# A change to a kernel

A Trainium2 kernel in raw Bass. Each change is traced through the code before it is run; then its result is given, and at the end why.

## The inputs

From the reference program:

~~~python
kernel_name = 'mk_prb_d1_jaxref_r8_73f4d4'
~~~

The reference program's inputs, by name, type and shape:

~~~text
L0_attn_hidden_states: float32 [32, 256, 128]
L0_attn_ln1_g: float32 [128]
L0_attn_ln1_b: float32 [128]
L0_attn_ln2_g: float32 [128]
L0_attn_ln2_b: float32 [128]
L0_attn_q_U: float32 [128, 16, 48]
L0_attn_q_V: float32 [16, 48, 8]
L0_attn_q_b: float32 [16, 8]
L0_attn_k_U: float32 [128, 16, 48]
L0_attn_k_V: float32 [16, 48, 8]
L0_attn_k_b: float32 [16, 8]
L0_attn_v_U: float32 [128, 16, 48]
L0_attn_v_V: float32 [16, 48, 8]
L0_attn_v_b: float32 [16, 8]
L0_attn_out_U: float32 [128, 96]
L0_attn_out_V: float32 [96, 128]
L0_attn_out_b: float32 [128]
L0_attn_fc1_U: float32 [128, 64]
L0_attn_fc1_V: float32 [64, 512]
L0_attn_fc1_b: float32 [512]
L0_attn_fc2_U: float32 [512, 64]
L0_attn_fc2_V: float32 [64, 128]
L0_attn_fc2_b: float32 [128]
L0_ffn_Wr: float32 [128, 9]
L0_ffn_Wg: float32 [9, 128, 352]
L0_ffn_Wu: float32 [9, 128, 352]
L0_ffn_Wd: float32 [9, 352, 128]
~~~

## The kernel

This version passes the check below. Parts that the changes do not touch are left out, as marked.

~~~python
from collections import namedtuple
from contextlib import ExitStack
import concourse.bass as bass
from concourse import mybir
F32 = mybir.dt.float32
F32R = mybir.dt.float32r
BF16 = mybir.dt.bfloat16
I32 = mybir.dt.int32
U32 = mybir.dt.uint32
ALU = mybir.AluOpType
ACT = mybir.ActivationFunctionType
AX = mybir.AxisListType
ds = bass.ds
P = 128
SEQ = 256
CHUNK = 512
TPC = CHUNK // P
# ... lines 18 to 24 stand in the diff
FF_CHUNKS = ((0, 128), (128, 128), (256, 96))
# ... lines 26 to 29 left out
def at(half, d):
    return Step(2 * half + d, d % 2, half + d // 2)
def layer_kernel(nc, x_in, w, out):
    tokens = x_in.shape[0] * x_in.shape[1]
    tiles = tokens // P
    chunks = tokens // CHUNK
# ... lines 36 to 41 left out
    xn_dram = nc.dram_tensor("xn_scratch", [tokens, P], F32, kind="Internal").ap()
# ... lines 43 to 49 stand in the diff
    with whole:
        ident = keep("ident", [P, P])
# ... lines 52 to 54 left out
        wo = keep("wo", [P, P])
        w1 = keep("w1", [P, HID])
# ... lines 57 to 72 stand in the diff
        experts(nc, locals())
        mlp_and_combine(nc, locals())
class Scope:
    def __init__(self, nc, stack, prefix):
        self.nc, self.stack, self.prefix = nc, stack, prefix
    def sb(self, name, shape, dtype=F32):
        return self.stack.enter_context(self.nc.sbuf_tensor(f"{self.prefix}_{name}", shape, dtype))
    def two(self, name, shape, dtype=F32):
        return [self.sb(f"{name}{k}", shape, dtype) for k in range(2)]
    def ps(self, name, shape):
        return self.stack.enter_context(self.nc.psum_tensor(f"{self.prefix}_{name}", shape, F32))
    def sem(self, name):
        return self.stack.enter_context(self.nc.semaphore(f"{self.prefix}_{name}"))
    def two_sems(self, name):
        return [self.sem(f"{name}{k}") for k in range(2)]
def prepare(nc, env):
    w = env["w"]
    tiles, chunks, slot_tiles, slots = env["tiles"], env["chunks"], env["slot_tiles"], env["slots"]
    ident, wq, wk, wv, wo = env["ident"], env["wq"], env["wk"], env["wv"], env["wo"]
    w1, w2, w_gate_up, w_down = env["w1"], env["w2"], env["w_gate_up"], env["w_down"]
    q_bias, k_bias, v_bias, mlp_bias = env["q_bias"], env["k_bias"], env["v_bias"], env["mlp_bias"]
    out_bias, fc2_bias = env["out_bias"], env["fc2_bias"]
    mix, slot_of, tile_expert = env["mix"], env["slot_of"], env["tile_expert"]
# ... lines 96 to 98 left out
    half = cols // 2
    with ExitStack() as stack:
# ... lines 101 to 111 left out
        v_b = s.sb("v_b", [P, P])
        zeros = s.sb("zeros", [P, 1024])
        ones = s.sb("ones", [P, P])
        before = s.sb("before", [P, P])
# ... lines 116 to 125 left out
        mean, var, tmp = s.sb("mean", [P, tiles]), s.sb("var", [P, tiles]), s.sb("tmp", [P, tiles])
        rstd, rstd2, std2 = s.sb("rstd", [P, tiles]), s.sb("rstd2", [P, tiles]), s.sb("std2", [P, tiles])
        xn = s.two("xn", [P, TPC, P])
# ... lines 129 to 138 left out
        run_tiles, end_a, end_b, base = (s.sb(n, [P, EXPERTS]) for n in ("run_tiles", "end_a", "end_b", "base"))
# ... lines 140 to 142 left out
        XL = 4
        x_loaded = [s.sem(f"x_loaded{k}") for k in range(XL)]
        bank = [s.ps(f"bank{k}", [P, 512]) for k in range(8)]
        small_loaded, diag_loaded, experts_loaded = s.sem("small_loaded"), s.sem("diag_loaded"), s.sem("experts_loaded")
        zero_filled = s.sem("zero_filled")
        const_ready, diag_cleared = s.sem("const_ready"), s.sem("diag_cleared")
        fold_pe, fold_act = s.sem("fold_pe"), s.sem("fold_act")
        stats_done, var_ready, pow_done = s.sem("stats_done"), s.sem("var_ready"), s.sem("pow_done")
        ln_step = s.sem("ln_step")
        xn_ready, xnr_ready, xt_turned, xt_ready = s.sem("xn_ready"), s.sem("xnr_ready"), s.sem("xt_turned"), s.sem("xt_ready")
# ... lines 153 to 159 stand in the diff
            @block.sync
            def _(sp):
                n = tiles // XL
                for k in range(XL):
                    sp.dma_start(x_all[:, k * n:(k + 1) * n, :], env["x_tiles"][:, k * n:(k + 1) * n, :]).then_inc(x_loaded[k], 16)
                sp.wait_ge(const_ready, N_CONST)
                rows = slots * P // (P * 1024)
# ... lines 167 to 207 left out
            def _(act):
                small = [0]
                def load(dst, src, columns=False):
                    act.dma_start(dst, src, allow_slow_non_contiguous=columns).then_inc(small_loaded, 16)
                    small[0] += 16
# ... lines 213 to 222 left out
                for dst, name in ((q_b, "q_b"), (k_b, "k_b")):
                    by_lane = w[name].rearrange("(g i) (e o) -> i e g o", i=LANES, o=1)
                    for i in range(LANES):
# ... lines 226 to 234 stand in the diff
                load(fc1_v[:], w["fc1_V"])
                load(fc2_u[:], w["fc2_U"].rearrange("(c p) r -> p c r", p=P))
# ... lines 237 to 356 left out
            def _(dve):
# ... lines 358 to 365 left out
                def step(ins):
                    steps[0] += 1
                    ins.then_inc(ln_step, 1)
                    dve.wait_ge(ln_step, steps[0])
# ... lines 370 to 411 left out
                dve.wait_ge(fold_pe, 13)
# ... lines 413 to 420 stand in the diff
                    ins.then_inc(route, 1)
# ... lines 422 to 424 left out
                left = logits
# ... lines 426 to 461 left out
                for k in range(2):
                    part = work[:].rearrange("p t e -> p (t e)")[:, k * half:(k + 1) * half]
# ... lines 464 to 474 left out
def attention(nc, env):
# ... lines 476 to 496 stand in the diff
        neg_max = [s.sb(f"neg_max{b}", [HEADS, SEQ], F32R) for b in range(2)]
        probs = s.sb("probs", [P, PT, CHUNK])
        ctx_t = s.sb("ctx_t", [P, GROUPS * SEQ])
# ... lines 500 to 511 stand in the diff
        q_split, k_split, v_ready = s.sem("q_split"), s.sem("k_split"), s.sem("v_ready")
        stack_free, stacked = s.sem("stack_free"), s.two_sems("stacked")
# ... lines 514 to 524 stand in the diff
        unit = 0
        for slot, n in zip(range(7, 24), (1, 2, 1, 2, 1, 2, 1, 2, 1, 1, 2, 1, 1, 2, 1, 1, 2)):
# ... lines 527 to 529 left out
        last_chunk = chunks - 1
        with nc.Block() as block:
            @block.sync
            def _(sp):
                def load_xt(c):
                    sp.dma_start(xt[c.parity][:], env["xt_dram"][ds(c.index * P, P), :]).then_inc(xt_loaded[c.parity], 16)
                def load_xn(c):
                    sp.dma_start(xn[c.parity][:], env["xn_tiles"][:, ds(c.index * TPC, TPC), :]).then_inc(xn_loaded[c.parity], 16)
                def stack_parts(c):
                    sp.wait_ge(q_split, c.index + 1)
# ... lines 540 to 582 stand in the diff
                stack_parts(at(0, 1))
# ... lines 584 to 587 left out
                    step(half, 2)
# ... lines 589 to 628 stand in the diff
                    pe.wait_ge(xt_loaded[c.parity], 16 * (c.turn + 1))
                    pe.wait_ge(free, n) if n is not None else None
                    pe.matmul(free_ps[bank][:], wq[:], xt[c.parity][:], start=True, stop=True).then_inc(q_done, 1)
                def project_k(c, bank, free, n):
                    pe.wait_ge(free, n) if n is not None else None
                    pe.matmul(free_ps[bank][:], wk[:], xt[c.parity][:], start=True, stop=True).then_inc(k_done, 1)
                def project_v(c, bank, free, n):
                    pe.wait_ge(free, n)
                    for t in range(TPC):
                        last = pe.matmul(free_ps[bank][:, t * P:(t + 1) * P], xt[c.parity][:, t * P:(t + 1) * P], wv[:], start=True, stop=True)
                    last.then_inc(v_done, 1)
# ... lines 640 to 706 stand in the diff
                    pe.wait_ge(free, n)
# ... lines 708 to 722 left out
                def project_out(seq, bank, free, n):
                    pe.wait_ge(ctx_turned_ready, seq + 1)
                    pe.wait_ge(free, n)
                    for t in range(2):
                        last = pe.matmul(free_ps[bank][:, t * P:(t + 1) * P], ctx_turned[:, t * P:(t + 1) * P], wo[:], start=True, stop=True)
                    last.then_inc(out_done, 1)
                def step(half, d):
                    p, nxt, far = at(half, d), at(half, d + 1), at(half, d + 2)
                    x = p.index
                    first, last = (isinstance(x, int) and x == k for k in (0, last_chunk))
                    two_left = isinstance(x, int) and x >= last_chunk - 1
                    before, here = 2 * x - 1, 2 * x
                    for slot in range(2 * UNITS):
                        score_unit(p, slot)
                        if slot == 0:
                            if first:
# ... lines 739 to 745 stand in the diff
                                project_v(nxt, 1, k_split, 2)
                            else:
                                project_v(nxt, 1, ctx_turned_ready, before)
# ... lines 749 to 766 stand in the diff
                                turn_max(nxt, 0, 0, max_copied, 2)
# ... lines 768 to 779 stand in the diff
                                context_back(here, 1, 0, max_copied, 2 * x + 3)
                        if slot == 19 and not two_left:
# ... lines 782 to 789 stand in the diff
                                context_again(here, 1, q_split, x + 3)
                        if slot == 23:
                            if two_left:
                                project_out(here, 0, ctx_ready, 2 * here + 2)
                            else:
                                project_out(here, 0, k_split, x + 3)
# ... lines 796 to 809 stand in the diff
# ... lines 810 to 818 left out
                end = 2 * chunks - 1
# ... lines 820 to 824 left out
            def _(act):
# ... lines 826 to 844 left out
                def copy_turned(seq, bank):
# ... lines 846 to 848 left out
                    act.copy(ctx_turned[:], free_ps[bank][:, 0:SEQ]).then_inc(ctx_turned_ready, 1)
                def step(half, d):
                    p, far = at(half, d), at(half, d + 2)
                    x = p.index
                    first = isinstance(x, int) and x == 0
# ... lines 854 to 864 stand in the diff
                        if slot == 20 and not two_left:
                            high_k(far, 0)
                        if slot == 21:
                            copy_turned(2 * x, 1)
# ... lines 869 to 882 left out
            def _(dve):
                def low_q(c, bank):
                    dve.wait_ge(q_hi_ready, c.index + 1)
                    dve.scalar_tensor_tensor(out=q_lo[:], in0=free_ps[bank][:], scalar=q_bias[:], in1=q_hi[:].bitcast(F32),
                                             op0=ALU.add, op1=ALU.subtract).then_inc(q_split, 1)
                def low_k(c, bank):
                    dve.wait_ge(k_hi_ready, c.index + 1)
                    dve.scalar_tensor_tensor(out=k_lo[:], in0=free_ps[bank][:], scalar=k_bias[:], in1=k_hi[:].bitcast(F32),
                                             op0=ALU.add, op1=ALU.subtract).then_inc(k_split, 1)
# ... lines 892 to 898 stand in the diff
                    dve.wait_ge(max_scores, 2 * UNITS * c.index + m + 1)
                    if u == 0 and not (isinstance(c.index, int) and c.index == 0):
                        dve.wait_ge(max_turned, 2 * c.index + b - 1)
                    n, t = (2, 1) if wide < 2 else (GROUPS, 0)
                    col = GROUPS * i + (2 * wide if wide < 2 else 0)
# ... lines 904 to 909 left out
                def normalise(seq, t, bank):
# ... lines 911 to 914 left out
                    rows = free_ps[bank][:].rearrange("p (h c) -> p h c", c=32)
                    dve.reciprocal(ctx_inv[:, t, :], rows[:, :, DH]).then_inc(inv_ready, 1)
                    dve.wait_ge(inv_ready, n + 1)
                    dve.tensor_tensor(ctx[:, t, :].rearrange("p (h e) -> p h e", e=DH), rows[:, :, 0:DH],
                                      ctx_inv[:, t, :].unsqueeze(2).to_broadcast([P, HEADS, DH]), ALU.mult).then_inc(ctx_ready, 1)
# ... lines 920 to 930 stand in the diff
                    first, last = (isinstance(x, int) and x == k for k in (0, last_chunk))
                    two_left = isinstance(x, int) and x >= last_chunk - 1
                    for slot in range(2 * UNITS):
# ... lines 934 to 955 left out
# ... lines 956 to 964 stand in the diff
                for m in range(2 * UNITS):
# ... lines 966 to 977 left out
def experts(nc, env):
# ... lines 979 to 983 left out
    with ExitStack() as stack:
# ... lines 985 to 995 left out
        x_loaded, y_stored = s.two_sems("x_loaded"), s.two_sems("y_stored")
# ... lines 997 to 999 left out
        def run(eng, first_step, step):
            end = (slot_tiles - 4) // 2
            first_step()
            step(0, 1, 3)
            step(0, 2, 3)
            with eng.Fori(1, end) as half:
                step(half, 1, 3)
                step(half, 2, 3)
            for j in range(2 * end + 1, slot_tiles):
                step(j // 2, j % 2, min(3, slot_tiles - j))
        with nc.Block() as block:
            @block.sync
            def _(sp):
                def load(c, early=False):
                    if not early:
                        sp.wait_ge(x_turned, c.index - 1)
                    sp.dma_start(x[c.parity][:], env["slot_x"][ds(c.index * P, P), :]).then_inc(x_loaded[c.parity], 16)
# ... lines 1017 to 1068 left out
                def step(half, d, left):
                    if left > 2:
                        turn_x(at(half, d + 2))
                    if left > 1:
                        gate_up(at(half, d + 1))
                    turn_hidden(at(half, d))
                    c = at(half, d - 1)
                    down(c, isinstance(c.index, int) and c.index == 0)
# ... lines 1077 to 1097 left out
                def step(half, d, left):
                    if left > 1:
                        silu(at(half, d + 1))
                    copy_hidden(at(half, d))
                run(act, first_step, step)
            @block.vector
            def _(dve):
# ... lines 1105 to 1125 left out
                def step(half, d, left):
                    if left > 2:
                        copy_x(at(half, d + 2))
                    if left > 1:
                        gated(at(half, d + 1))
                    copy_y(at(half, d - 1))
                run(dve, first_step, step)
                copy_y(at(slot_tiles // 2, -1))
# ... lines 1134 to 1140 stand in the diff
        mean, var, tmp, rstd, power = (s.sb(n, [P, tiles]) for n in ("mean", "var", "tmp", "rstd", "power"))
# ... lines 1142 to 1148 stand in the diff
        t_ps = s.ps("t_ps", [P, CHUNK])
        f_ps = [s.ps(f"f_ps{k}", [P, CHUNK]) for k in range(HCH)]
        o_ps = [s.ps(f"o_ps{k}", [P, CHUNK]) for k in range(2)]
        power_ready, var_ready, rstd_ready, ln_step = (s.sem(n) for n in ("power_ready", "var_ready", "rstd_ready", "ln_step"))
# ... lines 1153 to 1158 stand in the diff
        def run(eng, step):
            with eng.Fori(0, chunks // 2 - 1) as half:
                step(half, 0, 3)
                step(half, 1, 3)
            step(chunks // 2 - 1, 0, 2)
            step(chunks // 2 - 1, 1, 1)
# ... lines 1165 to 1181 stand in the diff
            def _(pool):
# ... lines 1183 to 1185 left out
                pool.tensor_tensor(rstd[:], var[:], power[:], ALU.pow).then_inc(rstd_ready, 1)
# ... lines 1187 to 1224 left out
                def step(half, d, left):
                    if left > 2:
                        turn(at(half, d + 2))
                    for k in range(HCH):
                        if left > 1:
                            fc1(at(half, d + 1), k)
                        fc2(at(half, d), k)
# ... lines 1232 to 1254 left out
                def step(half, d, left, early=False):
                    if left > 2:
                        copy_turned(at(half, d + 2))
                    if left > 1:
                        for k in range(HCH):
                            gelu(at(half, d + 1), k, early)
# ... lines 1261 to 1271 left out
            def _(dve):
# ... lines 1273 to 1283 left out
                step_of(dve.tensor_scalar(mean[:], mean[:], 0.5, None, ALU.mult))
# ... lines 1285 to 1307 stand in the diff
                    dve.wait_ge(sum_step, done + 3)
                    dve.wait_ge(gathered[c.parity], 16 * 2 * TPC * (c.turn + 1))
# ... lines 1310 to 1316 left out
                def step(half, d, left):
                    if left > 2:
                        normalise(at(half, d + 2))
                    add_up(at(half, d))
# ... lines 1321 to 1349 left out
~~~

## The check

Each version is built for the chip and then run in the instruction-level simulator with its race detector on. The run must end, and the outputs must be finite and agree with the reference within bounds. A version can fail by a data race, a semaphore race, a deadlock, NaN or inf, wrong values, a read of memory that it has not written, or a refusal by the build. The simulator fills memory that was never written with NaN and refuses most reads of bytes that still belong to an earlier tile.

## Change 1, to the kernel above

~~~diff
--- before.py
+++ after.py
@@ -18,7 +18,9 @@
 HEADS, DH = 16, 8
 LANES = 4
 GROUPS = HEADS // LANES
-ROWS = 24
+PARTS = 3
+ROWS = PARTS * DH
+MAX_ROW = LANES * ROWS
 LN_EPS = 1e-5
 MASKED = -1e30
 EXPERTS, FF = 9, 352
@@ -43,7 +45,9 @@
     xt_dram = nc.dram_tensor("xt_scratch", [chunks * P, CHUNK], F32, kind="Internal").ap()
     slot_x = nc.dram_tensor("slot_x", [slots, P], F32, kind="Internal").ap()
     slot_y = nc.dram_tensor("slot_y", [slots, P], F32, kind="Internal").ap()
+    h_dram = nc.dram_tensor("h_scratch", [tokens, P], F32, kind="Internal").ap()
     xn_tiles = xn_dram.rearrange("(n p) d -> p n d", p=P)
+    h_tiles = h_dram.rearrange("(n p) d -> p n d", p=P)
     whole = ExitStack()
     def keep(name, shape, dtype=F32):
         return whole.enter_context(nc.sbuf_tensor(name, shape, dtype))
@@ -57,16 +61,15 @@
         w2 = keep("w2", [P, HCH, P])
         q_bias = keep("q_bias", [P, 1])
         k_bias = keep("k_bias", [P, 1])
-        v_bias = keep("v_bias", [P, TPC, P])
+        v_bias = keep("v_bias", [P, P])
         mlp_bias = keep("mlp_bias", [P, HCH])
-        out_bias = keep("out_bias", [P, TPC, P])
-        fc2_bias = keep("fc2_bias", [P, TPC, P])
+        out_bias = keep("out_bias", [P, P])
+        fc2_bias = keep("fc2_bias", [P, P])
         w_gate_up = keep("w_gate_up", [P, EXPERTS, 2 * FF])
         w_down = keep("w_down", [P, EXPERTS, len(FF_CHUNKS), P])
         mix = keep("mix", [P, tiles, 2])
         slot_of = keep("slot_of", [P, tiles * 2], U32)
         tile_expert = keep("tile_expert", [1, slot_tiles], I32)
-        h_all = keep("h_all", [P, tiles * P])
         ln2_stats = keep("ln2_stats", [P, tiles * 6])
         prepare(nc, locals())
         attention(nc, locals())
@@ -153,7 +156,7 @@
         xn_stored, xt_stored = s.two_sems("xn_stored"), s.two_sems("xt_stored")
         logits_ready, logits_copied = s.sem("logits_ready"), s.sem("logits_copied")
         route, gap_ready, gap_exped, counted = (s.sem(n) for n in ("route", "gap_ready", "gap_exped", "counted"))
-        N_SMALL = 3 + 4 + 2 * LANES + 2 + 2 * TPC + 7
+        N_SMALL = 3 + 4 + 2 * LANES + 2 + 2 + 7
         N_DIAG = 6
         N_CONST = 9 + 8
         with nc.Block() as block:
@@ -226,9 +229,8 @@
                         load(dst[32 * i:32 * i + 32, :], by_lane[i], True)
                 load(fc1_b[:], w["fc1_b"].rearrange("(c p) -> p c", p=P), True)
                 load(v_b[:], w["v_b"].rearrange("h e -> (h e)").partition_broadcast(P))
-                for t in range(TPC):
-                    load(out_bias[:, t, :], w["out_b"].partition_broadcast(P))
-                    load(fc2_bias[:, t, :], w["fc2_b"].partition_broadcast(P))
+                load(out_bias[:], w["out_b"].partition_broadcast(P))
+                load(fc2_bias[:], w["fc2_b"].partition_broadcast(P))
                 load(out_u[:], w["out_U"])
                 load(out_v[:], w["out_V"])
                 load(fc1_u[:], w["fc1_U"])
@@ -413,8 +415,7 @@
                 dve.tensor_scalar(q_bias[:], bank[4][:, 0:1], q_b[:], float(DH) ** -0.5, ALU.add, ALU.mult)
                 dve.tensor_tensor(k_bias[:], bank[4][:, 1:2], k_b[:], ALU.add)
                 dve.tensor_tensor(mlp_bias[:], bank[4][:, 2:2 + HCH], fc1_b[:], ALU.add)
-                for t in range(TPC):
-                    dve.tensor_tensor(v_bias[:, t, :], bank[5][:, 0:P], v_b[:], ALU.add)
+                dve.tensor_tensor(v_bias[:], bank[5][:, 0:P], v_b[:], ALU.add)
                 routed = [0]
                 def link(ins):
                     routed[0] += 1
@@ -476,21 +477,18 @@
     chunks, slots = env["chunks"], env["slots"]
     ident, wq, wk, wv, wo = env["ident"], env["wq"], env["wk"], env["wv"], env["wo"]
     q_bias, k_bias, v_bias, out_bias = env["q_bias"], env["k_bias"], env["v_bias"], env["out_bias"]
-    h_all, ln2_stats, slot_of = env["h_all"], env["ln2_stats"], env["slot_of"]
+    ln2_stats, slot_of = env["ln2_stats"], env["slot_of"]
     UNITS = 12
     PT = 8
     with ExitStack() as stack:
         s = Scope(nc, stack, "att")
         ident_b = s.sb("ident_b", [P, P], BF16)
         mask_st = s.sb("mask_st", [P, LANES, P], BF16)
-        mask_ts = s.sb("mask_ts", [P, LANES, P], BF16)
-        ones = s.sb("ones", [P, CHUNK])
         xt = s.two("xt", [P, CHUNK])
         xn = s.two("xn", [P, TPC, P])
-        x_out = s.two("x_out", [P, TPC, P])
         slot_now = s.two("slot_now", [P, 2 * TPC], U32)
         q_hi, q_lo, k_hi, k_lo = (s.sb(n, [P, CHUNK], F32R) for n in ("q_hi", "q_lo", "k_hi", "k_lo"))
-        q_stack = s.two("q_stack", [P, GROUPS, CHUNK], F32R)
+        q_stack = s.two("q_stack", [P, GROUPS, LANES, CHUNK], F32R)
         k_stack = s.two("k_stack", [P, GROUPS, CHUNK], F32R)
         v_ones = s.two("v_ones", [P, TPC, HEADS, 32])
         row_max = s.two("row_max", [P, 2, HEADS])
@@ -500,12 +498,12 @@
         ctx_inv = s.sb("ctx_inv", [P, 2, HEADS])
         ctx = s.sb("ctx", [P, 2, P])
         ctx_turned = s.sb("ctx_turned", [P, SEQ])
+        h = s.two("h", [P, SEQ])
         t_ps = [s.ps(f"t_ps{k}", [P, CHUNK]) for k in range(2)]
         m_ps = [s.ps(f"m_ps{k}", [P, CHUNK]) for k in range(2)]
         pv_ps = s.ps("pv_ps", [P, GROUPS * SEQ])
         free_ps = [s.ps(f"free_ps{k}", [P, CHUNK]) for k in range(2)]
-        const_ready, rows_loaded = s.sem("const_ready"), s.sem("rows_loaded")
-        v_cleared = s.sem("v_cleared")
+        const_ready, cleared = s.sem("const_ready"), s.sem("cleared")
         xt_loaded, xn_loaded = s.two_sems("xt_loaded"), s.two_sems("xn_loaded")
         q_done, k_done, v_done = s.sem("q_done"), s.sem("k_done"), s.sem("v_done")
         q_hi_ready, k_hi_ready = s.sem("q_hi_ready"), s.sem("k_hi_ready")
@@ -514,11 +512,11 @@
         max_scores, max_taken = s.sem("max_scores"), s.sem("max_taken")
         max_turned, max_copied = s.sem("max_turned"), s.sem("max_copied")
         max_stacked = s.two_sems("max_stacked")
-        scores_done, exp_done = s.sem("scores_done"), s.sem("exp_done")
+        scores_done, exp_done, masked = s.sem("scores_done"), s.sem("exp_done"), s.sem("masked")
         pv_done, ctx_copied = s.sem("pv_done"), s.sem("ctx_copied")
         ctx_back, inv_ready, ctx_ready = s.sem("ctx_back"), s.sem("inv_ready"), s.sem("ctx_ready")
         ctx_again, ctx_turned_ready = s.sem("ctx_again"), s.sem("ctx_turned_ready")
-        out_done, h_done = s.sem("out_done"), s.sem("h_done")
+        out_done, h_done, h_stored = s.sem("out_done"), s.sem("h_done"), s.two_sems("h_stored")
         x_out_ready, slot_ready = s.sem("x_out_ready"), s.sem("slot_ready")
         scatter_started, scattered = s.sem("scatter_started"), s.two_sems("scattered")
         MAX_SLOTS = {}
@@ -540,43 +538,44 @@
                     sp.wait_ge(k_split, c.index + 1)
                     for i in range(LANES):
                         for part, (q, k) in enumerate(((q_hi, k_hi), (q_hi, k_lo), (q_lo, k_hi))):
-                            to = slice(32 * i + DH * part, 32 * i + DH * (part + 1))
+                            to = slice(ROWS * i + DH * part, ROWS * i + DH * (part + 1))
                             src = slice(32 * i, 32 * i + 32)
-                            sp.dma_start(q_stack[c.parity][to, :, :].bitcast(F32), q[src, :].bitcast(F32)).then_inc(stacked[c.parity], 16)
+                            sp.dma_start(q_stack[c.parity][to, :, i, :].bitcast(F32), q[src, :].bitcast(F32)).then_inc(stacked[c.parity], 16)
                             sp.dma_start(k_stack[c.parity][to, :, :].bitcast(F32), k[src, :].bitcast(F32)).then_inc(stacked[c.parity], 16)
                 def stack_max(c, b):
                     sp.wait_ge(max_copied, 2 * c.index + b + 1)
                     for i in range(LANES):
-                        sp.dma_start(q_stack[c.parity][32 * i + ROWS:32 * i + ROWS + 1, :, b * SEQ:(b + 1) * SEQ].bitcast(F32),
+                        sp.dma_start(q_stack[c.parity][MAX_ROW + i:MAX_ROW + i + 1, :, i, b * SEQ:(b + 1) * SEQ].bitcast(F32),
                                      neg_max[b][GROUPS * i:GROUPS * (i + 1), :].bitcast(F32)).then_inc(max_stacked[b], 16)
+                def store_h(c, b):
+                    seq = 2 * c.index + b
+                    sp.wait_ge(h_done, seq + 1)
+                    sp.dma_start(env["h_tiles"][:, ds(2 * seq, 2), :], h[b][:].rearrange("p (t d) -> p t d", d=P)).then_inc(h_stored[b], 16)
                 def step(half, d):
                     p = at(half, d)
                     first, last = (isinstance(p.index, int) and p.index == k for k in (0, last_chunk))
-                    one_left = isinstance(p.index, int) and p.index >= last_chunk - 2
-                    two_left = isinstance(p.index, int) and p.index >= last_chunk - 1
+                    three_ahead = not (isinstance(p.index, int) and p.index >= last_chunk - 2)
                     if not first and not last:
                         sp.wait_ge(scores_done, 2 * UNITS * p.index)
                         sp.sem_inc(stack_free, 1)
                         stack_parts(at(half, d + 1))
                     stack_max(p, 1)
-                    if not one_left:
+                    if not first:
+                        store_h(at(half, d - 1), 0)
+                    if three_ahead:
                         sp.wait_ge(v_done, p.index + 2)
                         load_xt(at(half, d + 3))
+                    if not first:
+                        store_h(at(half, d - 1), 1)
+                        if not last:
+                            load_xn(at(half, d + 1))
                     if not last:
                         stack_max(at(half, d + 1), 0)
-                    if not two_left:
-                        sp.wait_ge(x_out_ready, p.index + 1)
-                        sp.wait_ge(scattered[p.parity], 16 * 2 * TPC * (p.turn + 1))
-                        load_xn(at(half, d + 2))
                 load_xt(at(0, 0))
                 load_xt(at(0, 1))
                 load_xn(at(0, 0))
                 load_xn(at(0, 1))
-                sp.wait_ge(const_ready, 6)
-                for k in range(2):
-                    for i in range(LANES):
-                        row = k_stack[k][32 * i + ROWS:32 * i + ROWS + 1, :, :].bitcast(F32)
-                        sp.dma_start(row, ones[0:GROUPS, :]).then_inc(rows_loaded, 16)
+                sp.wait_ge(cleared, 6)
                 sp.wait_ge(v_done, 1)
                 load_xt(at(0, 2))
                 stack_parts(at(0, 0))
@@ -589,40 +588,48 @@
                 step(chunks // 2 - 2, 1)
                 step(chunks // 2 - 1, 0)
                 step(chunks // 2 - 1, 1)
+                for b in range(2):
+                    store_h(at(chunks // 2 - 1, 1), b)
+                    sp.wait_ge(h_stored[b], 16 * chunks)
             @block.gpsimd
             def _(pool):
-                for k in range(2):
-                    pool.memset(v_ones[k][:], 1.0).then_inc(v_cleared, 1)
                 pool.memset(mask_st[:], 0.0).then_inc(const_ready, 1)
-                pool.memset(mask_ts[:], 0.0).then_inc(const_ready, 1)
-                pool.memset(ones[:], 1.0).then_inc(const_ready, 1)
                 pool.tensor_copy(ident_b[:], ident[:]).then_inc(const_ready, 1)
                 pool.wait_ge(const_ready, 2)
                 pool.affine_select(out=mask_st[:], in_=mask_st[:], compare_op=ALU.is_ge, fill=MASKED, base=0,
                                    pattern=[[0, LANES], [-1, P]], channel_multiplier=1).then_inc(const_ready, 1)
-                pool.affine_select(out=mask_ts[:], in_=mask_ts[:], compare_op=ALU.is_ge, fill=MASKED, base=0,
-                                   pattern=[[0, LANES], [1, P]], channel_multiplier=-1).then_inc(const_ready, 1)
-                def residual_and_scatter(c, again):
-                    pool.wait_ge(xn_loaded[c.parity], 16 * (c.turn + 1))
-                    if again:
-                        pool.wait_ge(h_done, 2 * c.index - 2)
-                        pool.wait_ge(scattered[c.parity], 16 * 2 * TPC * c.turn)
-                    pool.tensor_tensor(x_out[c.parity][:], xn[c.parity][:], out_bias[:], ALU.add).then_inc(x_out_ready, 1)
-                    pool.tensor_copy(slot_now[c.parity][:], slot_of[:, ds(c.index * 2 * TPC, 2 * TPC)]).then_inc(slot_ready, 1)
-                    pool.wait_ge(slot_ready, c.index + 1)
-                    pool.sem_inc(scatter_started, 1)
-                    for t in range(TPC):
-                        for k in range(2):
-                            col = 2 * t + k
-                            pool.indirect_dma_start(env["slot_x"][:], bass.IndirectOffsetOnAxis(ap=slot_now[c.parity][:, col:col + 1], axis=0),
-                                                    xn[c.parity][:, t, :], None).then_inc(scattered[c.parity], 16)
-                residual_and_scatter(at(0, 0), False)
-                residual_and_scatter(at(0, 1), False)
+                pool.memset(v_ones[0][:], 1.0).then_inc(cleared, 1)
+                pool.memset(q_stack[1][:].bitcast(F32), 0.0).then_inc(cleared, 1)
+                pool.memset(v_ones[1][:], 1.0).then_inc(cleared, 1)
+                def scatter(c, col):
+                    t, k = divmod(col, 2)
+                    pool.indirect_dma_start(env["slot_x"][:], bass.IndirectOffsetOnAxis(ap=slot_now[c.parity][:, col:col + 1], axis=0),
+                                            xn[c.parity][:, t, :], None).then_inc(scattered[c.parity], 16)
+                def drop_future(c, m):
+                    pool.wait_ge(exp_done, 2 * UNITS * c.index + m + 1)
+                    lanes, queries = (2, SEQ) if m % UNITS < 8 else (LANES, P)
+                    diagonal = probs[:, m % PT, :].rearrange("p (i s) -> p i s", s=queries)[:, :, 0:P]
+                    pool.affine_select(out=diagonal, in_=diagonal, compare_op=ALU.is_ge, fill=0.0, base=0,
+                                       pattern=[[0, lanes], [1, P]], channel_multiplier=-1).then_inc(masked, 1)
+                def step(half, d):
+                    p = at(half, d)
+                    for slot in range(2 * UNITS):
+                        drop_future(p, slot)
+                        if slot == 0:
+                            pool.tensor_copy(slot_now[p.parity][:], slot_of[:, ds(p.index * 2 * TPC, 2 * TPC)]).then_inc(slot_ready, 1)
+                            pool.wait_ge(xn_loaded[p.parity], 16 * (p.turn + 1))
+                            pool.wait_ge(slot_ready, p.index + 1)
+                            pool.sem_inc(scatter_started, 1)
+                        if slot < 16 and slot % 2 == 1:
+                            scatter(p, slot // 2)
+                        if slot == 20:
+                            pool.wait_ge(scattered[p.parity], 16 * 2 * TPC * (p.turn + 1))
+                            pool.tensor_tensor(xn[p.parity][:], xn[p.parity][:], out_bias[:].unsqueeze(1).to_broadcast([P, TPC, P]), ALU.add).then_inc(x_out_ready, 1)
+                step(0, 0)
+                step(0, 1)
                 with pool.Fori(1, chunks // 2) as half:
-                    residual_and_scatter(at(half, 0), True)
-                    residual_and_scatter(at(half, 1), True)
-                for k in range(2):
-                    pool.wait_ge(scattered[k], 16 * 2 * TPC * (chunks // 2))
+                    step(half, 0)
+                    step(half, 1)
             @block.tensor
             def _(pe):
                 def project_q(c, bank, free, n):
@@ -640,67 +647,61 @@
                 def max_unit(c, m):
                     b, u = divmod(m, UNITS)
                     wide, i = divmod(u, LANES)
-                    r = slice(32 * i, 32 * i + ROWS)
                     ps, q, k = m_ps[m % 2], q_stack[c.parity], k_stack[c.parity]
                     lo, hi = b * SEQ, b * SEQ + P
                     if m == 0:
-                        pe.wait_ge(stacked[c.parity], 16 * 2 * 3 * LANES * (c.turn + 1))
+                        pe.wait_ge(stacked[c.parity], 16 * 2 * PARTS * LANES * (c.turn + 1))
                     if not (isinstance(c.index, int) and c.index == 0 and m < 2):
                         pe.wait_ge(max_taken, 2 * UNITS * c.index + m - 1)
                     if wide < 2:
                         for n in range(2):
                             g = 2 * wide + n
-                            pe.matmul(ps[:, n * SEQ:(n + 1) * SEQ], q[r, g, hi:hi + P], k[r, g, lo:lo + SEQ],
+                            pe.matmul(ps[:, n * SEQ:(n + 1) * SEQ], q[0:MAX_ROW, g, i, hi:hi + P], k[0:MAX_ROW, g, lo:lo + SEQ],
                                       start=(n == 0), stop=False, skip_group_check=True)
                         last = pe.matmul(ps[:].rearrange("p (n t) -> p n t", n=2)[:, :, P:SEQ], ident_b[:], mask_st[:, 0:2, :],
                                          start=False, stop=True, skip_group_check=True)
                     else:
                         for g in range(GROUPS):
-                            pe.matmul(ps[:, g * P:(g + 1) * P], q[r, g, lo:lo + P], k[r, g, lo:lo + P],
+                            pe.matmul(ps[:, g * P:(g + 1) * P], q[0:MAX_ROW, g, i, lo:lo + P], k[0:MAX_ROW, g, lo:lo + P],
                                       start=(g == 0), stop=False, skip_group_check=True)
                         last = pe.matmul(ps[:], ident_b[:], mask_st[:].rearrange("p g t -> p (g t)"), start=False, stop=True, skip_group_check=True)
                     last.then_inc(max_scores, 1)
                 def score_unit(c, m):
                     b, u = divmod(m, UNITS)
-                    wide, i = divmod(u, LANES)
-                    r = slice(32 * i, 32 * i + ROWS + 1)
+                    rows = slice(0, MAX_ROW + LANES)
                     ps, q, k = t_ps[m % 2], q_stack[c.parity], k_stack[c.parity]
-                    lo, hi = b * SEQ, b * SEQ + P
+                    lo, hi, end = b * SEQ, b * SEQ + P, (b + 1) * SEQ
                     if u == 0:
                         pe.wait_ge(max_stacked[b], 16 * LANES * (c.index + 1))
                     if not (isinstance(c.index, int) and c.index == 0 and m < 2):
                         pe.wait_ge(exp_done, 2 * UNITS * c.index + m - 1)
-                    if wide < 2:
-                        for n in range(2):
-                            g = 2 * wide + n
-                            pe.matmul(ps[:, n * SEQ:(n + 1) * SEQ], k[r, g, lo:lo + P], q[r, g, lo:lo + SEQ],
-                                      start=(n == 0), stop=False, skip_group_check=True)
-                        last = pe.matmul(ps[:].rearrange("p (n t) -> p n t", n=2)[:, :, 0:P], ident_b[:], mask_ts[:, 0:2, :],
-                                         start=False, stop=True, skip_group_check=True)
+                    if u < 8:
+                        g, pair = divmod(u, 2)
+                        keys, queries, lanes = k[rows, g, lo:hi], slice(lo, end), slice(2 * pair, 2 * pair + 2)
                     else:
-                        for g in range(GROUPS):
-                            pe.matmul(ps[:, g * P:(g + 1) * P], k[r, g, hi:hi + P], q[r, g, hi:hi + P],
-                                      start=(g == 0), stop=False, skip_group_check=True)
-                        last = pe.matmul(ps[:], ident_b[:], mask_ts[:].rearrange("p g t -> p (g t)"), start=False, stop=True, skip_group_check=True)
-                    last.then_inc(scores_done, 1)
+                        g = u - 8
+                        keys, queries, lanes = k[rows, g, hi:end], slice(hi, end), slice(0, LANES)
+                    pe.matmul(ps[:].rearrange("p (i s) -> p i s", s=queries.stop - queries.start), keys, q[rows, g, lanes, queries],
+                              start=True, stop=True).then_inc(scores_done, 1)
                 def probs_times_v(c, n):
                     b, wide = divmod(n, 3)
-                    pe.wait_ge(exp_done, 2 * UNITS * c.index + 4 * (n + 1))
+                    pe.wait_ge(masked, 2 * UNITS * c.index + 4 * (n + 1))
                     if n == 0:
                         pe.wait_ge(v_ready, c.index + 1)
                     if wide == 0 and not (isinstance(c.index, int) and c.index == 0 and b == 0):
                         pe.wait_ge(ctx_copied, 2 * c.index + b)
                     for n_g in range(2 if wide < 2 else GROUPS):
                         for i in range(LANES):
-                            pt = probs[:, (4 * n + i) % PT, :]
                             if wide < 2:
                                 g = 2 * wide + n_g
+                                pt = probs[:, (4 * n + 2 * n_g + i // 2) % PT, i % 2 * SEQ:(i % 2 + 1) * SEQ]
                                 last = pe.matmul(pv_ps[32 * i:32 * i + 32, g * SEQ:(g + 1) * SEQ], v_ones[c.parity][:, 2 * b, g * LANES + i, :],
-                                                 pt[:, n_g * SEQ:(n_g + 1) * SEQ], start=(n_g == 0), stop=False, skip_group_check=True)
+                                                 pt, start=(n_g == 0), stop=False, skip_group_check=True)
                             else:
                                 g = n_g
+                                pt = probs[:, (4 * n + g) % PT, i * P:(i + 1) * P]
                                 last = pe.matmul(pv_ps[32 * i:32 * i + 32, g * SEQ + P:(g + 1) * SEQ], v_ones[c.parity][:, 2 * b + 1, g * LANES + i, :],
-                                                 pt[:, g * P:(g + 1) * P], start=False, stop=(g % 2 == 1), skip_group_check=True)
+                                                 pt, start=False, stop=(g % 2 == 1), skip_group_check=True)
                     last.then_inc(pv_done, 1)
                 def turn_max(c, b, bank, free, n):
                     pe.wait_ge(max_taken, UNITS * (2 * c.index + b + 1))
@@ -739,7 +740,7 @@
                                 turn_max(p, 1, 0, max_copied, 1)
                             else:
                                 turn_max(p, 1, 0, h_done, before)
-                        if slot == 1 and not first:
+                        if slot == 2 and not first:
                             probs_times_v(at(half, d - 1), 5)
                         if slot == 3 and not last:
                             if first:
@@ -749,18 +750,19 @@
                         if slot == 4 and not first:
                             context_back(before, 0, 0, max_copied, 2 * x + 2)
                         if slot == 5:
-                            probs_times_v(p, 0)
                             if last:
                                 context_back(before, 1, 1, ctx_turned_ready, before)
                             elif not first:
                                 context_back(before, 1, 1, v_ready, x + 2)
+                        if slot == 6:
+                            probs_times_v(p, 0)
                         if slot == 8 and not first:
                             context_again(before, 0, ctx_ready, 2 * before + 1)
-                        if slot == 9:
+                        if slot == 10:
                             probs_times_v(p, 1)
-                        if slot == 10 and not first:
-                            project_out(before, 1, ctx_ready, 2 * before + 2)
-                        if slot == 13:
+                            if not first:
+                                project_out(before, 1, ctx_ready, 2 * before + 2)
+                        if slot == 14:
                             probs_times_v(p, 2)
                         if slot == 16 and not last:
                             if first:
@@ -768,12 +770,12 @@
                             else:
                                 turn_max(nxt, 0, 0, ctx_turned_ready, 2 * x)
                         if slot == 17:
-                            probs_times_v(p, 3)
                             if first:
                                 context_back(here, 0, 1, v_ready, 2)
                             else:
                                 context_back(here, 0, 1, h_done, 2 * x)
                         if slot == 18:
+                            probs_times_v(p, 3)
                             if last:
                                 context_back(here, 1, 0, ctx_turned_ready, 2 * x)
                             else:
@@ -782,8 +784,9 @@
                             project_q(far, 1, ctx_ready, 2 * here + 1)
                         if slot == 20 and not two_left:
                             project_k(far, 0, ctx_ready, 2 * here + 2)
+                        if slot == 22:
+                            probs_times_v(p, 4)
                         if slot == 21:
-                            probs_times_v(p, 4)
                             if two_left:
                                 context_again(here, 1, ctx_ready, 2 * here + 1)
                             else:
@@ -796,14 +799,13 @@
                         if not last:
                             for m in MAX_SLOTS.get(slot, ()):
                                 max_unit(nxt, m)
-                pe.wait_ge(const_ready, 6)
-                pe.wait_ge(v_cleared, 2)
+                pe.wait_ge(const_ready, 3)
                 project_q(at(0, 0), 1, None, None)
                 project_k(at(0, 0), 0, None, None)
                 project_v(at(0, 0), 1, q_split, 1)
                 project_q(at(0, 1), 0, k_split, 1)
                 project_k(at(0, 1), 1, v_ready, 1)
-                pe.wait_ge(rows_loaded, 16 * 2 * LANES)
+                pe.wait_ge(cleared, 6)
                 for m in range(2 * UNITS):
                     max_unit(at(0, 0), m)
                     if m == 2 * UNITS - 1:
@@ -854,11 +856,11 @@
                     two_left = isinstance(x, int) and x >= last_chunk - 1
                     for slot in range(2 * UNITS):
                         exp_unit(p, slot)
-                        if slot == 1 and not first:
+                        if slot == 2 and not first:
                             copy_context(2 * x - 1)
                         if slot == 8 and not first:
                             copy_turned(2 * x - 1, 0)
-                        if slot == 13:
+                        if slot == 14:
                             copy_context(2 * x)
                         if slot == 19 and not two_left:
                             high_q(far, 1)
@@ -892,7 +894,7 @@
                 def copy_v(c, bank):
                     dve.wait_ge(v_done, c.index + 1)
                     dve.tensor_tensor(v_ones[c.parity][:, :, :, 0:DH], free_ps[bank][:].rearrange("p (t h e) -> p t h e", t=TPC, e=DH),
-                                      v_bias[:].rearrange("p t (h e) -> p t h e", e=DH), ALU.add).then_inc(v_ready, 1)
+                                      v_bias[:].rearrange("p (h e) -> p h e", e=DH).unsqueeze(1).to_broadcast([P, TPC, HEADS, DH]), ALU.add).then_inc(v_ready, 1)
                 def take_max(c, m):
                     b, u = divmod(m, UNITS)
                     wide, i = divmod(u, LANES)
@@ -920,11 +922,12 @@
                 def add_residual(seq, c, b, bank):
                     dve.wait_ge(out_done, seq + 1)
                     dve.wait_ge(x_out_ready, c.index + 1)
-                    rows = h_all[:, ds(seq * SEQ, SEQ)]
-                    dve.tensor_tensor(rows, free_ps[bank][:, 0:SEQ], x_out[c.parity][:, 2 * b:2 * b + 2, :].rearrange("p t d -> p (t d)"), ALU.add).then_inc(h_done, 1)
+                    if not (isinstance(c.index, int) and c.index == 0):
+                        dve.wait_ge(h_stored[b], 16 * c.index)
+                    dve.tensor_tensor(h[b][:], free_ps[bank][:, 0:SEQ], xn[c.parity][:, 2 * b:2 * b + 2, :].rearrange("p t d -> p (t d)"), ALU.add).then_inc(h_done, 1)
                     dve.wait_ge(h_done, seq + 1)
                     for t in range(2):
-                        dve.bn_stats(ln2_stats[:, ds((seq * 2 + t) * 6, 6)], h_all[:, ds(seq * SEQ + t * P, P)])
+                        dve.bn_stats(ln2_stats[:, ds((seq * 2 + t) * 6, 6)], h[b][:, t * P:(t + 1) * P])
                 def step(half, d):
                     p, prev, nxt, far = at(half, d), at(half, d - 1), at(half, d + 1), at(half, d + 2)
                     x = p.index
@@ -956,9 +959,12 @@
                         if not last:
                             for m in MAX_SLOTS.get(slot, ()):
                                 take_max(nxt, m)
-                dve.wait_ge(v_cleared, 2)
+                dve.memset(q_stack[0][:].bitcast(F32), 0.0).then_inc(cleared, 1)
+                for k in range(2):
+                    dve.memset(k_stack[k][MAX_ROW:MAX_ROW + LANES, :, :].bitcast(F32), 1.0).then_inc(cleared, 1)
                 low_q(at(0, 0), 1)
                 low_k(at(0, 0), 0)
+                dve.wait_ge(cleared, 6)
                 copy_v(at(0, 0), 1)
                 low_q(at(0, 1), 0)
                 low_k(at(0, 1), 1)
@@ -1134,7 +1140,7 @@
 def mlp_and_combine(nc, env):
     chunks, tiles = env["chunks"], env["tiles"]
     ident, w1, w2, mlp_bias, fc2_bias = env["ident"], env["w1"], env["w2"], env["mlp_bias"], env["fc2_bias"]
-    mix, slot_of, h_all, ln2_stats = env["mix"], env["slot_of"], env["h_all"], env["ln2_stats"]
+    mix, slot_of, ln2_stats = env["mix"], env["slot_of"], env["ln2_stats"]
     mix_cols = mix[:].rearrange("p t k -> p (t k)")
     with ExitStack() as stack:
         s = Scope(nc, stack, "mlp")
@@ -1142,7 +1148,9 @@
         hn = s.two("hn", [P, TPC, P])
         hn_t = s.two("hn_t", [P, CHUNK])
         mid = s.two("mid", [P, HCH, CHUNK])
+        h = s.two("h", [P, TPC, P])
         x = s.two("x", [P, TPC, P])
+        h_again = s.two("h_again", [P, TPC, P])
         total = s.two("total", [P, TPC, P])
         slot_now = s.two("slot_now", [P, 2 * TPC], U32)
         rows = s.two("rows", [P, 2 * TPC, P])
@@ -1153,6 +1161,7 @@
         hn_ready, hn_turned, hn_copied = s.sem("hn_ready"), s.sem("hn_turned"), s.sem("hn_copied")
         fc1_done, mid_ready, fc2_done = s.sem("fc1_done"), s.sem("mid_ready"), s.sem("fc2_done")
         gather_started = s.sem("gather_started")
+        h_loaded = s.two_sems("h_loaded")
         x_loaded, gathered, stored = s.two_sems("x_loaded"), s.two_sems("gathered"), s.two_sems("stored")
         slot_ready, sum_step, total_ready = s.sem("slot_ready"), s.sem("sum_step"), s.sem("total_ready")
         SUMS = 3 + 2
@@ -1165,17 +1174,32 @@
         with nc.Block() as block:
             @block.sync
             def _(sp):
-                def load(c):
+                def load_h(c):
+                    sp.dma_start(h[c.parity][:], env["h_tiles"][:, ds(c.index * TPC, TPC), :]).then_inc(h_loaded[c.parity], 16)
+                def load_residual(c):
                     sp.dma_start(x[c.parity][:], env["x_tiles"][:, ds(c.index * TPC, TPC), :]).then_inc(x_loaded[c.parity], 16)
+                    sp.dma_start(h_again[c.parity][:], env["h_tiles"][:, ds(c.index * TPC, TPC), :]).then_inc(x_loaded[c.parity], 16)
                 def step(half, d, left):
                     c = at(half, d)
+                    if left > 4:
+                        sp.wait_ge(hn_ready, c.index + 3)
+                        load_h(at(half, d + 4))
                     sp.wait_ge(total_ready, c.index + 1)
                     sp.dma_start(env["out_tiles"][:, ds(c.index * TPC, TPC), :], total[c.parity][:]).then_inc(stored[c.parity], 16)
                     if left > 2:
-                        load(at(half, d + 2))
-                load(at(0, 0))
-                load(at(0, 1))
-                run(sp, step)
+                        load_residual(at(half, d + 2))
+                for d in range(2):
+                    load_h(at(0, d))
+                for d in range(2):
+                    load_residual(at(0, d))
+                for d in range(2):
+                    sp.wait_ge(hn_ready, d + 1)
+                    load_h(at(0, d + 2))
+                with sp.Fori(0, chunks // 2 - 2) as half:
+                    step(half, 0, 5)
+                    step(half, 1, 5)
+                for j in range(chunks - 4, chunks):
+                    step(j // 2, j % 2, chunks - j)
                 for k in range(2):
                     sp.wait_ge(stored[k], 16 * (chunks // 2))
             @block.gpsimd
@@ -1285,23 +1309,23 @@
                 dve.scalar_tensor_tensor(out=var[:], in0=tmp[:], scalar=0.25, in1=var[:], op0=ALU.mult, op1=ALU.add).then_inc(var_ready, 1)
                 dve.wait_ge(rstd_ready, 1)
                 def normalise(c, early=False):
+                    dve.wait_ge(h_loaded[c.parity], 16 * (c.turn + 1))
                     if not early:
                         dve.wait_ge(hn_turned, c.index - 1)
                     for t in range(TPC):
                         tile = c.index * TPC + t
-                        last = dve.tensor_scalar(hn[c.parity][:, t, :], h_all[:, ds(tile * P, P)], mean[:, ds(tile, 1)], rstd[:, ds(tile, 1)],
+                        last = dve.tensor_scalar(hn[c.parity][:, t, :], h[c.parity][:, t, :], mean[:, ds(tile, 1)], rstd[:, ds(tile, 1)],
                                                  ALU.subtract, ALU.mult)
                     last.then_inc(hn_ready, 1)
                 def add_up(c):
                     sums = total[c.parity]
-                    dve.wait_ge(x_loaded[c.parity], 16 * (c.turn + 1))
+                    dve.wait_ge(x_loaded[c.parity], 32 * (c.turn + 1))
                     if not (isinstance(c.turn, int) and c.turn == 0):
                         dve.wait_ge(stored[c.parity], 16 * c.turn)
                     done = SUMS * c.index
-                    dve.tensor_tensor(sums[:].rearrange("p t d -> p (t d)"), x[c.parity][:].rearrange("p t d -> p (t d)"),
-                                      h_all[:, ds(c.index * CHUNK, CHUNK)], ALU.add).then_inc(sum_step, 1)
+                    dve.tensor_tensor(sums[:], x[c.parity][:], h_again[c.parity][:], ALU.add).then_inc(sum_step, 1)
                     dve.wait_ge(sum_step, done + 1)
-                    dve.tensor_tensor(sums[:], sums[:], fc2_bias[:], ALU.add).then_inc(sum_step, 1)
+                    dve.tensor_tensor(sums[:], sums[:], fc2_bias[:].unsqueeze(1).to_broadcast([P, TPC, P]), ALU.add).then_inc(sum_step, 1)
                     dve.wait_ge(sum_step, done + 2)
                     dve.wait_ge(fc2_done, c.index + 1)
                     dve.tensor_tensor(sums[:], o_ps[c.parity][:].rearrange("p (t d) -> p t d", d=P), sums[:], ALU.add).then_inc(sum_step, 1)
~~~

### Trace

1. Hunks in order.
- Constants: PARTS=3, ROWS=24, MAX_ROW=96.
- New DRAM `h_dram`/`h_tiles`; `h_all` removed; `v_bias`, `out_bias`, `fc2_bias` shrink to [P,P], and N_SMALL uses 2 in place of 2*TPC.
- Attention buffers: `mask_ts`, `ones`, `x_out` removed. `q_stack` becomes [P,4,4,512] per parity, `h` is added, and semaphores `cleared`, `masked`, `h_stored` appear.
- SP: stacking rows 24i, max rows 96+i, `store_h`, `load_xn` moved.
- Pool: clears, `drop_future`, scatter spread over slots, residual added in place in `xn`.
- PE: `max_unit` with K=96, `score_unit` with K=100, new probs indexing, slots shifted.
- ACT: two copy slots shifted. DVE: `copy_v`, `add_residual`, clears.
- MLP: `h`, `h_again`, `h_loaded`, and a new SP schedule.

2. Small loads. Two bias loads replace 2*TPC of them, and N_SMALL drops the same amount, so the total agrees. `v_bias` is written once from bank[5], and its reader broadcasts over TPC.

3. Are all 100 contraction rows written? `to = ROWS*i + DH*part` covers 24i+8part..+8: for i=0, rows 0-23; for i=3, rows 72-95. K rows 96-99 are set to 1.0 by the DVE memset, which starts at partition 96. Q is zeroed in full, then DMAs fill rows 24i.. and 96+i of lane i only. The lane's product is therefore its own 24 rows plus its own negative max. Zero rows meet finite K values.

4. Count of `cleared`: Pool adds 3 (v_ones[0], q_stack[1], v_ones[1]), DVE adds 3 (q_stack[0], two k_stack rows), total 6. SP waits 6 before `stack_parts(at(0,0))`, PE before the first `max_unit`, DVE before `copy_v`. Could this cycle? DVE's `low_q` needs PE's `project_q`, which needs `const_ready` 3. Pool raises that by memset, copy and one affine_select, with no wait on others. DVE's clears precede its waits. No cycle.

5. Stacking DMAs. The q destination is [8,4,512] with group step 2048 elements, source [32,512]. `k_stack` keeps the same pairing of shapes, and `stack_max` already used a strided [1,4,256] destination against [4,256]. The source steps partitions only in dim 0. The destination's later dims stay inside a row. Sizes match: 16384 elements each. Reuse: chunk x+1 overwrites parity of x-1 after `scores_done >= 24x`, when all scores of x-1 have completed.

6. Matmul legality. `q[rows,g,lanes,queries]` is [100,2,256] or [100,4,128], 512 columns either way, one 2 KiB bank, with start and stop both true. Max units write two 256-column or four 128-column pieces; the first start clears the bank and later ones use disjoint columns, as the Trainium skill's PSUM page allows. The mask matmul then adds to columns already written.

7. Do probs and values line up? Unit u<8 holds g=u//2, pair=u%2. PV for n reads slot 4n+2n_g+i//2, half i%2. With n=1, n_g=1, i=3: slot 7, and unit 7 has g=3, pair 1, lanes 2 and 3. Right. For wide=2, slot 4n+g and column i*P match unit 8+g. For b=1, n=3 starts at 12, as does unit 12.

8. Causal mask. Scores are keys by queries; `drop_future` keeps query minus key >= 0. For m%12<8 the diagonal is the first 128 queries of each lane; for the other units all four lanes are diagonal. Unmasked future scores pass through exp first: can they become inf? The row maximum covers only allowed keys, so exponents may be positive, but normalised inputs give nothing near 88, and the select overwrites them with 0.0. It is a data-dependent risk, small.

9. Probs reuse. PV waits `masked >= 24x+4(n+1)`, and each mask follows its own `exp_done`, so PV is ordered behind both. `exp_unit`'s wait is left out. With eight slots, unit 8 must follow PV 0 (PE slot 6), unit 12 PV 1 (10), unit 16 PV 2 (14), unit 20 PV 3 (18), next unit 0 PV 4 (22), next unit 4 PV 5 (slot 2). Each PV is issued before the score it frees, so no cycle. PV 3 waits `ctx_copied` 2x+1, given by ACT at slot 14; `copy_context(2x)` needs PV 2, also at slot 14.

10. `xn` life. Chunk x: loaded, scattered in slots 1-15, `scattered >= 128*(turn+1)` at slot 20, then the in-place add, then `x_out_ready`. DVE reads both halves behind x+1. SP reloads that parity as chunk x+2 in step x+1 after `store_h(x,1)` waited `h_done >= 2x+2`. That closes both the scatter's reads and DVE's reads. `slot_now` is rewritten only after the same slot-20 wait two chunks earlier. Step x=1 loads 2; step last-1 loads the last; the last loads none.

11. Pool stall as a deadlock? Pool slot 0 of step x needs `xn` x, whose load waits `v_done` x+1 and `h_done` 2x-2. PE supplies these in step x-1 at slots 3 and 10, and DVE's residual there needs `x_out_ready` x-1, from Pool's step x-2. SP's `stack_max(p,1)` still precedes the new waits, and `stack_max(x+1,0)` is needed only at the next step's slot 0. No ring.

12. `h` life. DVE waits `h_stored[b] >= 16x` before chunk x; SP's store of x-1, b=0 is in step x and of b=1 likewise, while DVE writes (x,0) late in step x and (x,1) in step x+1. bn_stats follows `h_done`. SP ends with both at 16*chunks, so DRAM is complete before the MLP reads it. One store per semaphore is in flight at a time.

13. MLP. `load_h(c+4)` waits `hn_ready` c+3, so normalise(c+2), the same parity's last reader, is over. Initial loads give 0-3; the loop runs c=0..chunks-5, reaching chunks-1. Residual pairs add 32 per turn, and DVE waits 32(turn+1). The next pair is issued after `total_ready`. DVE order per step is normalise(c+2) and then `add_up(c)`, matching SP's two waits.

14. Operand shapes. `copy_v` in1 is [P,4,16,8] with a zero outer step, three free dims, which the three 3-D patterns of a tensor_tensor hold. Pool touches only SBUF.

15. Space. `q_stack` grows by 48 KiB; `h_all` (tiles*512 B), `x_out`, `mask_ts` and `ones` go away. The lines of some kept buffers are left out, so the exact total cannot be formed. The printed attention buffers come to about 140 KiB and the kept weights to about 50 KiB, under roughly 208 KiB.

16. Forecast: no fault found. The riskiest new access is the reload of `xn` over the in-place residual, closed by `sp.wait_ge(h_done, seq + 1)` in `store_h` before `load_xn`. What remains open is space and the hidden `exp_unit` and DVE slots. The version is expected to pass.

Verdict before the run: it passes the check (chance of passing: 82 in 100).

### Result

The version produced NaN or inf.

~~~text
NonfiniteError: dt.float32@att_t_ps0_set:[[512, 128], [1, 512]]_acted has 10 nonfinite elements, 0.0152587890625%
~~~

## Trying a fix

Step 8 found this risk and judged it small. The message's 10 nonfinite elements of the 512 by 128 view of `att_t_ps0`, marked `_acted`, fit exp overflow on unmasked future scores. `drop_future` comes too late; the mask must enter PSUM before exp, inside `score_unit`.

~~~diff
--- before.py
+++ after.py
@@ -485,4 +485,5 @@
         ident_b = s.sb("ident_b", [P, P], BF16)
         mask_st = s.sb("mask_st", [P, LANES, P], BF16)
+        mask_ts = s.sb("mask_ts", [P, LANES, P], BF16)
         xt = s.two("xt", [P, CHUNK])
         xn = s.two("xn", [P, TPC, P])
@@ -595,8 +596,11 @@
             def _(pool):
                 pool.memset(mask_st[:], 0.0).then_inc(const_ready, 1)
+                pool.memset(mask_ts[:], 0.0).then_inc(const_ready, 1)
                 pool.tensor_copy(ident_b[:], ident[:]).then_inc(const_ready, 1)
-                pool.wait_ge(const_ready, 2)
+                pool.wait_ge(const_ready, 3)
                 pool.affine_select(out=mask_st[:], in_=mask_st[:], compare_op=ALU.is_ge, fill=MASKED, base=0,
                                    pattern=[[0, LANES], [-1, P]], channel_multiplier=1).then_inc(const_ready, 1)
+                pool.affine_select(out=mask_ts[:], in_=mask_ts[:], compare_op=ALU.is_ge, fill=MASKED, base=0,
+                                   pattern=[[0, LANES], [1, P]], channel_multiplier=-1).then_inc(const_ready, 1)
                 pool.memset(v_ones[0][:], 1.0).then_inc(cleared, 1)
                 pool.memset(q_stack[1][:].bitcast(F32), 0.0).then_inc(cleared, 1)
@@ -682,6 +686,8 @@
                         g = u - 8
                         keys, queries, lanes = k[rows, g, hi:end], slice(hi, end), slice(0, LANES)
-                    pe.matmul(ps[:].rearrange("p (i s) -> p i s", s=queries.stop - queries.start), keys, q[rows, g, lanes, queries],
-                              start=True, stop=True).then_inc(scores_done, 1)
+                    scores = ps[:].rearrange("p (i s) -> p i s", s=queries.stop - queries.start)
+                    pe.matmul(scores, keys, q[rows, g, lanes, queries], start=True, stop=False, skip_group_check=True)
+                    pe.matmul(scores[:, :, 0:P], ident_b[:], mask_ts[:, lanes, :],
+                              start=False, stop=True, skip_group_check=True).then_inc(scores_done, 1)
                 def probs_times_v(c, n):
                     b, wide = divmod(n, 3)
@@ -800,5 +806,5 @@
                             for m in MAX_SLOTS.get(slot, ()):
                                 max_unit(nxt, m)
-                pe.wait_ge(const_ready, 3)
+                pe.wait_ge(const_ready, 5)
                 project_q(at(0, 0), 1, None, None)
                 project_k(at(0, 0), 0, None, None)
~~~

Every future score gets -1e30 before exp, which then gives zero, while allowed scores gain zero. The packed matmul, the `masked` order and the buffers stay. `const_ready` now totals five, which the tensor engine waits for, and `scores_done` still rises once per unit. `mask_ts` costs 1 KiB per partition. Space and a later race that the NaN stop hid remain the main risks. Chance of passing: 84 in 100.

The patched version passed the check.

The pass confirms that masking before exp cures the fault; it was not run on a chip. The body of `exp_unit` is left out, so that it applies exp to `t_ps` with no cap on the scores is inferred from the message and from this pass. The diagonal mask is back on the tensor engine, so `drop_future` now only writes zeros over zeros. The `masked` wait must stay while `drop_future` writes `probs`; if that select were removed, `probs_times_v` would have to wait on `exp_done` again. The raised Pool wait was not tested alone. In "512 by 128 view", `[[512, 128], [1, 512]]` means 128 partitions of 512 elements. "must enter PSUM" is too strong: capping the scores before exp would also bound them.

## Why change 1 failed

The rule is softmax arithmetic: subtracting a row maximum bounds only the elements which that maximum covers. `max_unit` takes it over allowed keys, and fp32 exp overflows near 88.7. Before the change the `mask_ts` matmul in `score_unit` protected the remaining keys.

On a chip likely only the checker objects: `probs_times_v` waits on `masked`. That holds if `affine_select` replaces an inf outright, which was not run.

The trace in hindsight. Step 8 reached the very place and dropped it. It noted "The row maximum covers only allowed keys, so exponents may be positive", then assumed "normalised inputs give nothing near 88" with no bound from any printed line. Normalised tokens do not bound a score, since the q and k weights and biases scale it. The first query makes this plainest, since its maximum is over a single key.

The step also leaned on "the select overwrites them with 0.0", although the check reports nonfinite values on the way, as the result shows. The diff itself showed the bound being lost: the mask matmul over `mask_ts`, which stood before the exp, was removed and replaced by a select after it. Step 16 then left this risk out, named the `xn` reload as riskiest and listed only space and hidden slots as open. The counts in steps 4, 7, 9, 10 and 13 hold on recount.

To carry over. When a causal mask moves from before the exp to after it, check whether the subtracted maximum still covers every element the exp sees. If it covers only the allowed ones, the masked elements can overflow, and a later overwrite does not hide that from a check on intermediates.
